# Final residual and expert sums moved from VectorE to TensorE identity matmuls accumulating in PSUM, with the last layernorm reading PSUM

A Trainium2 kernel in raw Bass, reviewed for correctness before it was run.

## The reference

~~~python
import numpy as np
import jax
import jax.numpy as jnp
def _softmax(x, axis=-1):
    return jax.nn.softmax(x, axis=axis)
def _gelu(x):
    return jax.nn.gelu(x, approximate=True)
def _silu(x):
    return jax.nn.silu(x)
def _sigmoid(x):
    return jax.nn.sigmoid(x)
def _layernorm(x, axis=-1, eps=1e-05):
    m = jnp.mean(x, axis=axis, keepdims=True)
    v = jnp.var(x, axis=axis, keepdims=True)
    return (x - m) / jnp.sqrt(v + eps)
def _scatter_add(tgt, idx, src, axis=0):
    return tgt.at[idx].add(src)
def _segment_sum(src, seg, n):
    return jax.ops.segment_sum(src, seg, n)
kernel_name = 'mk_decoder_postln_d1_seqx_r8_f85116'
def setup_inputs(seed: int=0):
    np.random.seed(seed)
    _w = jnp.asarray
    def _rec_inputs():
        import jax
        import jax.numpy as jnp
        _rk = jax.random.key(seed)
        x = 7.22e-05 + 1 * jax.random.normal(jax.random.fold_in(_rk, 1), (16, 128, 128), jnp.float32)
        _lenS = 128 - jax.random.randint(jax.random.fold_in(_rk, 7), (16,), 0, max(1, 128 // 4) + 1, jnp.int32)
        _lenS2 = 120 - jax.random.randint(jax.random.fold_in(_rk, 8), (16,), 0, max(1, 120 // 4) + 1, jnp.int32)
        _ctx_1024P = jax.random.normal(jax.random.fold_in(_rk, 11), (16, 16, 128), jnp.float32)
        _ctx_1024c = jax.random.dirichlet(jax.random.fold_in(_rk, 511), 0.3 * jnp.ones((16,), jnp.float32), (16, 120))
        _ctx_1024t = jnp.einsum('bsk,bkd->bsd', _ctx_1024c, _ctx_1024P)
        _ctx_1024t = _ctx_1024t * jax.lax.rsqrt(jnp.mean(jnp.square(_ctx_1024t)) + 1e-12) * 0.953939
        ctx_1024 = -0.000514642 + 1.00011 * (_ctx_1024t + 0.3 * jax.random.normal(jax.random.fold_in(_rk, 611), (16, 120, 128), jnp.float32))
        return (x, ctx_1024)
    x, ctx_1024 = _rec_inputs()
    def _L0_attn_setup():
        import jax, jax.numpy as jnp
        import numpy as np
        D_MODEL = 128
        NUM_HEADS = 16
        HEAD_DIM = D_MODEL // NUM_HEADS
        BATCH = 4
        SEQ = 256
        def circulant(x, c, b):
            d = c.shape[0]
            y = jnp.fft.irfft(jnp.fft.rfft(x, axis=-1) * jnp.fft.rfft(c), n=d, axis=-1)
            return y + b
        key = jax.random.key(seed)
        ks = jax.random.split(key, 9)
        scale = 1.0 / np.sqrt(D_MODEL)
        inp = {'x': jax.random.normal(ks[0], (BATCH, SEQ, D_MODEL), dtype=jnp.float32), 'wq_c': jax.random.normal(ks[1], (D_MODEL,), dtype=jnp.float32) * scale, 'wq_b': jnp.zeros((D_MODEL,), dtype=jnp.float32), 'wk_c': jax.random.normal(ks[2], (D_MODEL,), dtype=jnp.float32) * scale, 'wk_b': jnp.zeros((D_MODEL,), dtype=jnp.float32), 'wv_c': jax.random.normal(ks[3], (D_MODEL,), dtype=jnp.float32) * scale, 'wv_b': jnp.zeros((D_MODEL,), dtype=jnp.float32), 'wo_c': jax.random.normal(ks[4], (D_MODEL,), dtype=jnp.float32) * scale, 'wo_b': jnp.zeros((D_MODEL,), dtype=jnp.float32)}
        return inp
    _L0_attn_all = _L0_attn_setup()
    _L0_attn_in = {k: v for k, v in _L0_attn_all.items() if k in ('wq_c', 'wq_b', 'wk_c', 'wk_b', 'wv_c', 'wv_b', 'wo_c', 'wo_b')}
    del _L0_attn_all
    def _L0_xattn_setup():
        import jax, jax.numpy as jnp
        import numpy as np
        B, L_ENC, L_DEC, D = (16, 64, 128, 128)
        key = jax.random.key(seed)
        k1, k2, k3, k4, k5, k6 = jax.random.split(key, 6)
        encoder_hc = jax.random.normal(k1, (B, L_ENC, D), dtype=jnp.float32)
        decoder_hq = jax.random.normal(k2, (B, L_DEC, D), dtype=jnp.float32)
        w_sim = jax.random.normal(k3, (3 * D,), dtype=jnp.float32) * 0.02
        b_sim = jax.random.normal(k4, (1,), dtype=jnp.float32) * 0.02
        W_qv = jax.random.normal(k5, (4 * D, D), dtype=jnp.float32) * 0.02
        b_qv = jax.random.normal(k6, (D,), dtype=jnp.float32) * 0.02
        return {'encoder_hc': encoder_hc, 'decoder_hq': decoder_hq, 'w_sim': w_sim, 'b_sim': b_sim, 'W_qv': W_qv, 'b_qv': b_qv}
    _L0_xattn_all = _L0_xattn_setup()
    _L0_xattn_in = {k: v for k, v in _L0_xattn_all.items() if k in ('w_sim', 'b_sim', 'W_qv', 'b_qv')}
    del _L0_xattn_all
    def _L0_ffn_setup():
        import jax, jax.numpy as jnp
        import numpy as np
        ALPHA = 1.702
        LIMIT = 7.0
        TOPK = 2
        D, I, E = (128, 256, 8)
        B, S = (2, 256)
        def swiglu(x):
            g = x[..., ::2]
            l = x[..., 1::2]
            g = jnp.minimum(g, LIMIT)
            l = jnp.clip(l, -LIMIT, LIMIT)
            return g * jax.nn.sigmoid(ALPHA * g) * (l + 1.0)
        key = jax.random.key(seed)
        ks = jax.random.split(key, 16)
        sc = 0.02
        n = lambda k, shape, s=sc: jax.random.normal(k, shape, dtype=jnp.float32) * s
        return {'x': jax.random.normal(ks[0], (B, S, D), dtype=jnp.float32), 'gate_w': n(ks[1], (E, D)), 'gate_b': n(ks[2], (E,)), 'w1': n(ks[3], (E, D, 2 * I)), 'b1': n(ks[4], (E, 2 * I)), 'w3': n(ks[5], (E, D, 2 * I)), 'b3': n(ks[6], (E, 2 * I)), 'w2': n(ks[7], (E, I, D)), 'b2': n(ks[8], (E, D)), 'sw1': n(ks[9], (D, 2 * I)), 'sb1': n(ks[10], (2 * I,)), 'sw3': n(ks[11], (D, 2 * I)), 'sb3': n(ks[12], (2 * I,)), 'sw2': n(ks[13], (I, D)), 'sb2': n(ks[14], (D,))}
    _L0_ffn_all = _L0_ffn_setup()
    _L0_ffn_in = {k: v for k, v in _L0_ffn_all.items() if k in ('gate_w', 'gate_b', 'w1', 'b1', 'w3', 'b3', 'w2', 'b2', 'sw1', 'sb1', 'sw3', 'sb3', 'sw2', 'sb2')}
    del _L0_ffn_all
    return {'x': x, 'ctx_1024': ctx_1024, 'L0_attn_wq_c': _L0_attn_in['wq_c'], 'L0_attn_wq_b': _L0_attn_in['wq_b'], 'L0_attn_wk_c': _L0_attn_in['wk_c'], 'L0_attn_wk_b': _L0_attn_in['wk_b'], 'L0_attn_wv_c': _L0_attn_in['wv_c'], 'L0_attn_wv_b': _L0_attn_in['wv_b'], 'L0_attn_wo_c': _L0_attn_in['wo_c'], 'L0_attn_wo_b': _L0_attn_in['wo_b'], 'L0_xattn_w_sim': _L0_xattn_in['w_sim'], 'L0_xattn_b_sim': _L0_xattn_in['b_sim'], 'L0_xattn_W_qv': _L0_xattn_in['W_qv'], 'L0_xattn_b_qv': _L0_xattn_in['b_qv'], 'L0_ffn_gate_w': _L0_ffn_in['gate_w'], 'L0_ffn_gate_b': _L0_ffn_in['gate_b'], 'L0_ffn_w1': _L0_ffn_in['w1'], 'L0_ffn_b1': _L0_ffn_in['b1'], 'L0_ffn_w3': _L0_ffn_in['w3'], 'L0_ffn_b3': _L0_ffn_in['b3'], 'L0_ffn_w2': _L0_ffn_in['w2'], 'L0_ffn_b2': _L0_ffn_in['b2'], 'L0_ffn_sw1': _L0_ffn_in['sw1'], 'L0_ffn_sb1': _L0_ffn_in['sb1'], 'L0_ffn_sw3': _L0_ffn_in['sw3'], 'L0_ffn_sb3': _L0_ffn_in['sb3'], 'L0_ffn_sw2': _L0_ffn_in['sw2'], 'L0_ffn_sb2': _L0_ffn_in['sb2']}
def reference(x, ctx_1024, L0_attn_wq_c, L0_attn_wq_b, L0_attn_wk_c, L0_attn_wk_b, L0_attn_wv_c, L0_attn_wv_b, L0_attn_wo_c, L0_attn_wo_b, L0_xattn_w_sim, L0_xattn_b_sim, L0_xattn_W_qv, L0_xattn_b_qv, L0_ffn_gate_w, L0_ffn_gate_b, L0_ffn_w1, L0_ffn_b1, L0_ffn_w3, L0_ffn_b3, L0_ffn_w2, L0_ffn_b2, L0_ffn_sw1, L0_ffn_sb1, L0_ffn_sw3, L0_ffn_sb3, L0_ffn_sw2, L0_ffn_sb2):
    import jax
    import jax.numpy as jnp
    def _L0_attn_ref(x, wq_c, wq_b, wk_c, wk_b, wv_c, wv_b, wo_c, wo_b):
        import jax, jax.numpy as jnp
        import numpy as np
        D_MODEL = 128
        NUM_HEADS = 16
        HEAD_DIM = D_MODEL // NUM_HEADS
        BATCH = 4
        SEQ = 256
        def circulant(x, c, b):
            d = c.shape[0]
            y = jnp.fft.irfft(jnp.fft.rfft(x, axis=-1) * jnp.fft.rfft(c), n=d, axis=-1)
            return y + b
        bs, seq_len, dm = x.shape
        Q = circulant(x, wq_c, wq_b)
        K = circulant(x, wk_c, wk_b)
        V = circulant(x, wv_c, wv_b)
        Q = Q.reshape(bs, seq_len, NUM_HEADS, HEAD_DIM)
        K = K.reshape(bs, seq_len, NUM_HEADS, HEAD_DIM)
        V = V.reshape(bs, seq_len, NUM_HEADS, HEAD_DIM)
        scale = HEAD_DIM ** (-0.5)
        attn_logits = jnp.einsum('bqhd,bkhd->bhqk', Q, K) * scale
        attn_weights = jax.nn.softmax(attn_logits, axis=-1)
        out_heads = jnp.einsum('bhqk,bkhd->bqhd', attn_weights, V)
        out_merge = out_heads.reshape(bs, seq_len, dm)
        out = circulant(out_merge, wo_c, wo_b)
        return out
    def _L0_xattn_ref(encoder_hc, decoder_hq, w_sim, b_sim, W_qv, b_qv):
        import jax, jax.numpy as jnp
        import numpy as np
        B, L_ENC, L_DEC, D = (16, 64, 128, 128)
        d = encoder_hc.shape[-1]
        w1, w2, w3 = (w_sim[:d], w_sim[d:2 * d], w_sim[2 * d:])
        Sim = (encoder_hc @ w1)[:, :, None] + (decoder_hq @ w2)[:, None, :] + jnp.einsum('bid,bjd->bij', encoder_hc * w3, decoder_hq) + b_sim[0]
        A = jax.nn.softmax(Sim, axis=2)
        hq_hat = jnp.einsum('bij,bjd->bid', A, decoder_hq)
        Batt = jax.nn.softmax(jnp.max(Sim, axis=2), axis=1)
        hc_bar = jnp.einsum('bi,bid->bd', Batt, encoder_hc)[:, None, :]
        hc_hat = jnp.broadcast_to(hc_bar, encoder_hc.shape)
        feats = jnp.concatenate([encoder_hc, hq_hat, encoder_hc * hq_hat, encoder_hc * hc_hat], axis=-1)
        hcq = feats @ W_qv + b_qv
        return hcq
    def _L0_ffn_ref(x, gate_w, gate_b, w1, b1, w3, b3, w2, b2, sw1, sb1, sw3, sb3, sw2, sb2):
        import jax, jax.numpy as jnp
        import numpy as np
        ALPHA = 1.702
        LIMIT = 7.0
        TOPK = 2
        D, I, E = (128, 256, 8)
        B, S = (2, 256)
        def swiglu(x):
            g = x[..., ::2]
            l = x[..., 1::2]
            g = jnp.minimum(g, LIMIT)
            l = jnp.clip(l, -LIMIT, LIMIT)
            return g * jax.nn.sigmoid(ALPHA * g) * (l + 1.0)
        b, s, d = x.shape
        xt = x.reshape(-1, d)
        scores = jax.nn.softmax(xt @ gate_w.T, axis=-1)
        biased = scores + gate_b
        _, idx = jax.lax.top_k(biased, TOPK)
        weights = jnp.take_along_axis(scores, idx, axis=-1)
        comb = (weights[..., None] * jax.nn.one_hot(idx, E, dtype=xt.dtype)).sum(1)
        def body(acc, p):
            ew1, eb1, ew3, eb3, ew2, eb2, ce = p
            h = swiglu((xt @ ew1 + eb1) * (xt @ ew3 + eb3))
            return (acc + ce[:, None] * (h @ ew2 + eb2), None)
        routed, _ = jax.lax.scan(body, jnp.zeros_like(xt), (w1, b1, w3, b3, w2, b2, comb.T))
        shared = swiglu((xt @ sw1 + sb1) * (xt @ sw3 + sb3)) @ sw2 + sb2
        return (routed + shared).reshape(b, s, d)
    x = _layernorm(x + _L0_attn_ref(x, L0_attn_wq_c, L0_attn_wq_b, L0_attn_wk_c, L0_attn_wk_b, L0_attn_wv_c, L0_attn_wv_b, L0_attn_wo_c, L0_attn_wo_b), axis=-1)
    x = _layernorm(x + _L0_xattn_ref(x, ctx_1024, L0_xattn_w_sim, L0_xattn_b_sim, L0_xattn_W_qv, L0_xattn_b_qv), axis=-1)
    x = _layernorm(x + _L0_ffn_ref(x, L0_ffn_gate_w, L0_ffn_gate_b, L0_ffn_w1, L0_ffn_b1, L0_ffn_w3, L0_ffn_b3, L0_ffn_w2, L0_ffn_b2, L0_ffn_sw1, L0_ffn_sb1, L0_ffn_sw3, L0_ffn_sb3, L0_ffn_sw2, L0_ffn_sb2), axis=-1)
    return x
_drawn_inputs = setup_inputs
def setup_inputs(seed=0):
    import zlib
    import numpy as np
    out = dict(_drawn_inputs(seed))
    spreads = {'L0_attn_wq_b': (0.0, 0.527),
     'L0_attn_wk_b': (0.0, 2.0),
     'L0_attn_wv_b': (0.0, 0.1),
     'L0_attn_wo_b': (0.0, 0.1)}
    factors = {'L0_ffn_gate_w': 8.0,
     'L0_ffn_gate_b': 8.0,
     'L0_ffn_w1': 8.0,
     'L0_ffn_b1': 8.0,
     'L0_ffn_w3': 8.0,
     'L0_ffn_b3': 8.0,
     'L0_ffn_w2': 8.0,
     'L0_ffn_b2': 61.405,
     'L0_ffn_sw1': 6.867,
     'L0_ffn_sb1': 8.0,
     'L0_ffn_sw3': 6.936,
     'L0_ffn_sb3': 8.0,
     'L0_ffn_sw2': 6.859,
     'L0_ffn_sb2': 22.896}
    for name, (base, spread) in spreads.items():
        noise = np.random.default_rng([zlib.crc32(name.encode()), seed]).standard_normal(out[name].shape)
        drawn = base * np.exp(spread * noise) if base else spread * noise
        out[name] = jnp.asarray(drawn.astype(out[name].dtype))
    for name, factor in factors.items():
        out[name] = (out[name] * factor).astype(out[name].dtype)
    return out
~~~

## The kernel before

This version passed the check below.

Parts that the change does not touch are left out, as marked.

~~~python
from contextlib import ExitStack
import numpy as np
import concourse.bass as bass
from concourse import mybir
F32 = mybir.dt.float32
F32R = mybir.dt.float32r
BF16 = mybir.dt.bfloat16
I32 = mybir.dt.int32
ALU = mybir.AluOpType
ACT = mybir.ActivationFunctionType
AX = mybir.AxisListType
P = 128
B = 16
D = 128
NC = 120
NC1 = NC + 1
H, HD = 16, 8
E = 8
I2, I = 512, 256
G4 = 4
NG = B // G4
U = 4
HG = H // U
RQ = 3 * HD
RM = RQ + 2
SCALE = float(HD) ** -0.5
EPS = 1e-5
ALPHA, LIMIT = 1.702, 7.0
BIG = 1e30
SG = 2
NA = B - G4 * SG
NR = (2 * B * P + E * (P - 1)) // P
NE = (2 * (NG - 1) * G4 * P - E * (P - 1)) // P
NT = NR + NA
BROWS = ((E + 1) * I2 // P, (E + 1) * I2 // P, (E + 1) * D // P)
LEAD = 7
GROUP_STEPS = {-4: 0, -3: 1, 0: 2}
FIRST_SLOT, LAST_SLOT = -G4 * U - 4, 72
EARLY = (7,)
MIDDLE = (5, 6)
PREP_SLOT = -11
X_SLOTS = {-7: 1, 1: 2, 9: 3}
SHARED_SLOT, SHARED_SLOTS = 25, 18
PAD_LOAD = 9
LAST_ROUTING = {6: (0,), 7: (1, 2), 8: (3, 4), 9: (5,), 10: (6, 7), 11: (8,)}
LAST_COUNT, LAST_TILES, LAST_TABLE = 10, 12, 13
RING = 4
XW = D + 2
CAP = B * P + P
DUMMY = E * CAP
TOKENS = B * P
SMALL = 10
COUNT_STEP, ROUTE_STEPS = 7, 10
HALVE_SLOTS = {14: E, **{36 + e: e for e in range(E)}}
UP_SLOTS = {**{15 + 4 * e: e for e in range(E - 2)}, 62: E - 2, 63: E - 1}
DOWN_SLOTS = {13 + 4 * k: (2 * k, 2 * k + 1) for k in range(E // 2)}
ROUTE_SLOT = 25
SCATTER_SLOT = ROUTE_SLOT + ROUTE_STEPS
FFN_SLOT = 67
EARLY_TILES = ROUTE_SLOT + G4 * U * (NG - 2) + ROUTE_STEPS - 1
def decoder_layer(nc, x, ctx_1024, wq_c, wq_b, wk_c, wk_b, wv_c, wv_b, wo_c, wo_b, w_sim, b_sim, W_qv, b_qv,
                  gate_w, gate_b, w1, b1, w3, b3, w2, b2, sw1, sb1, sw3, sb3, sw2, sb2, out):
    circ_scr = nc.dram_tensor("circ_scr", (4, 2 * D), F32)
    bias_scr = nc.dram_tensor("bias_scr", (3, sum(BROWS), P), BF16)
    parts_scr = nc.dram_tensor("parts_scr", (NG, 2, H, 3, HD, G4 * P), F32)
    xs = nc.dram_tensor("xs", (DUMMY + P, XW), F32)
    ys = nc.dram_tensor("ys", (2 * TOKENS + RING * P, D), F32)
    ctx = ExitStack()
    with ctx:
        def sb(name, shape, dt=F32):
            return ctx.enter_context(nc.sbuf_tensor(name, shape, dt))
        def ps(name, shape):
            return ctx.enter_context(nc.psum_tensor(name, shape, F32))
        def sem(name):
            return ctx.enter_context(nc.semaphore(name))
# ... lines 76 to 110 left out
        X = sb("X", [P, B, D])
        X2 = sb("X2", [P, B, XW])
        X2T = sb("X2T", [P, 2, P])
        XT = sb("XT", [P, 2, G4 * P])
# ... lines 115 to 121 left out
        PT = sb("PT", [P, 4, HG * P])
# ... lines 123 to 129 left out
        XB = sb("XB", [P, 2, D])
        R = sb("R", [P, 2, D])
# ... lines 132 to 146 left out
        A = sb("A", [P, 2, NC1])
        AT = sb("AT", [NC1, 2, P])
# ... lines 149 to 183 left out
        row_of = sb("row_of", [1, NR], I32)
        XR = sim_add[:].rearrange("p b j -> p (b j)")[:, 0:RING * XW].rearrange("p (r x) -> p r x", r=RING)
        row_dest = sb("row_dest", [P, 2 * RING], I32)
        row_weight = sb("row_weight", [P, 2 * RING])
        spare = sb("spare", [P, 2 * RING])
        XH = sb("XH", [P, 2, 3 * P])
        up1, prod = PT[:, 0:2, :], PT[:, 2:4, :]
        gclip, lclip = XT[:, 0, :].rearrange("p (q n) -> p q n", q=2), XT[:, 1, :].rearrange("p (q n) -> p q n", q=2)
        after_v = Vz[:].rearrange("p b g j c -> p (b g j c)")
        th, gate = (after_v[:, k * 2 * I:(k + 1) * 2 * I].rearrange("p (q n) -> p q n", q=2) for k in range(2))
        hid = sb("hid", [P, 2, I])
        hidT = [hid[:].rearrange("p k n -> p (k n)"), W1[:, (E - 2) * I2:(E - 1) * I2]]
        b1_col, b3_col = sb("b1_col", [P, 2, 2]), sb("b3_col", [P, 2, 2])
        x2_of = [W[:, (E - 1) * I2:E * I2] for W in (W1, W3)]
        lin_g, lin_l = XH[:].rearrange("p k n -> p (k n)")[:, 0:G4 * P], PT[:, 3, :]
        YO = sim_rhs[:].rearrange("p b j -> p (b j)")[:, 0:RING * D].rearrange("p (r x) -> p r x", r=RING)
        Z = X
        Y = [t[:].bitcast(F32).rearrange("p k j (c n) -> p (k j c) n", n=D) for t in (Qst, Kst)]
        S = PT
        after_r = R[:].rearrange("p k d -> p (k d)")
        stats3 = after_r[:, 0:6 * B].rearrange("p (b o) -> p b o", o=6)
        meanvar3 = after_r[:, 6 * B:8 * B].rearrange("p (b o) -> p b o", o=2)
        vareps3 = sb("vareps3", [P, B])
        rstd3 = sb("rstd3", [P, B])
        shift3 = sb("shift3", [P, B])
        pS = ps("pS", [P, 2, 512])
        pT = ps("pT", [P, 2, 512])
        pO = ps("pO", [P, 512])
        pM = ps("pM", [P, 512])
        pX = ps("pX", [P, 2, 512])
        s_x = [sem(f"s_x{g}") for g in range(NG)]
        s_circw = sem("s_circw")
        s_circ = sem("s_circ")
        s_small = sem("s_small")
        s_qkb = sem("s_qkb")
        s_ctx = sem("s_ctx")
        s_biasf = sem("s_biasf")
# ... lines 221 to 255 left out
        inv_sb, attn_sb = sem("inv_sb"), sem("attn_sb")
        o_ps, r_sb, mv_sb, ve_sb, rs_sb, x1_sb = (sem(n) for n in ("o_ps", "r_sb", "mv_sb", "ve_sb", "rs_sb", "x1_sb"))
        x1T_ps, x1T_sb, x1b_sb = sem("x1T_ps"), sem("x1T_sb"), sem("x1b_sb")
        sim_ps, nm_sb, ae_sb, ai_sb, a_sb = (sem(n) for n in ("sim_ps", "nm_sb", "ae_sb", "ai_sb", "a_sb"))
        aT_ps, top_sb, be_sb, bi_sb, aT_sb = (sem(n) for n in ("aT_ps", "top_sb", "be_sb", "bi_sb", "aT_sb"))
        hq_ps, hq_sb, hqx_sb = sem("hq_ps"), sem("hq_sb"), sem("hqx_sb")
        hc_ps, hc_sb, wx_sb = sem("hc_ps"), sem("hc_sb"), sem("wx_sb")
        x2_ps, r2_sb, mv2_sb, ve2_sb, rs2_sb, x2_sb = (sem(n) for n in ("x2_ps", "r2_sb", "mv2_sb", "ve2_sb", "rs2_sb", "x2_sb"))
        x2T_ps, x2T_sb = sem("x2T_ps"), sem("x2T_sb")
        gwT_ps, gwT_sb = sem("gwT_ps"), sem("gwT_sb")
        cT_ps, cT_sb, sr_sb = (sem(n) for n in ("cT_ps", "cT_sb", "sr_sb"))
        bias_step = sem("bias_step")
        w2_half = sem("w2_half")
        lg_ps, lg_sb, rt, rlog_sb, rexp_sb, picked, cnt_ps, cnt_sb, slots_sb, tab_sb, pad_sb, marked = (
            sem(n) for n in ("lg_ps", "lg_sb", "rt", "rlog_sb", "rexp_sb", "picked", "cnt_ps", "cnt_sb", "slots_sb", "tab_sb", "pad_sb", "marked"))
        t_ps, xh_sb, a_ps, b_ps, up1_sb, prod_sb = (sem(n) for n in ("t_ps", "xh_sb", "a_ps", "b_ps", "up1_sb", "prod_sb"))
        g_sb, lin_gate_sb, th_sb, h_sb, y_ps, y_sb = (sem(n) for n in ("g_sb", "lin_gate_sb", "th_sb", "h_sb", "y_ps", "y_sb"))
        meta_sb, spare_sb = sem("meta_sb"), sem("spare_sb")
        f1_sb, f2_sb, f3_sb, fs_sb, fm_sb, fv_sb, fr_sb, fo_sb, fo2_sb = (
            sem(n) for n in ("f1_sb", "f2_sb", "f3_sb", "fs_sb", "fm_sb", "fv_sb", "fr_sb", "fo_sb", "fo2_sb"))
        block = ctx.enter_context(nc.Block())
        def chain_steps(n):
            t, j = n // U, n % U
            found = [(t - 2, 4 + j)] + ([(t - 3, 8)] if j == 0 else [])
            if j:
                found.append((t - 1, j))
            return [(b, k) for b, k in found if 0 <= b < B]
        def group_step(n):
            for g in range(NG):
                if n - G4 * U * (g - 1) in GROUP_STEPS:
                    return g, GROUP_STEPS[n - G4 * U * (g - 1)]
            return None
        def logit_bank(b):
            return pM[:, 0:E] if b < B - 2 else pX[:, b % 2, 0:E]
        def count_bank(g):
            return pM[:, 0:2 * G4 * E] if g < NG - 1 else pX[:, 1, 0:2 * G4 * E]
        def shared_batch(pos):
            return G4 * SG + pos
        def shared_use(n):
            g, i = divmod(n - SHARED_SLOT, SHARED_SLOTS)
            return (g, i // 2) if 0 <= g < SG and i % 2 == 0 else None
        def x2T(b):
            return x2_of[b // G4][:, qcols(b)] if b < G4 * SG else X2T[:, b % 2, :]
        def scat_sem(g):
            return s_scat_last if g == NG - 1 else s_scat
        def qcols(b):
            return slice((b % G4) * P, (b % G4 + 1) * P)
        @block.sync
        def _(sp):
            for k, c in enumerate((wq_c, wk_c, wv_c, wo_c)):
                sp.dma_start(circ_scr.ap()[k].rearrange("(r n) -> r n", r=2),
                             bass.AP(c.tensor, 0, [[0, 2], [1, D]])).then_inc(s_circw, 16)
            def load_x(g):
                sp.dma_start(X[:, G4 * g:G4 * g + G4, :], x[G4 * g:G4 * g + G4].rearrange("b s d -> s b d")).then_inc(s_x[g], 16)
            load_x(0)
# ... lines 311 to 448 left out
            for g in range(NG):
                for k in range(2):
                    sp.dma_start(Y[k][:, g * G4:(g + 1) * G4, :],
                                 ys.ap()[k * TOKENS + g * G4 * P:k * TOKENS + (g + 1) * G4 * P, :].rearrange(
                                     "(b s) d -> s b d", s=P)).then_inc(s_y[g], 16)
            for g in range(NG):
                sp.wait_ge(fo_sb, g + 1)
                if g == NG - 1:
                    sp.wait_ge(fo2_sb, 1)
                sp.dma_start(out[g * G4:(g + 1) * G4].rearrange("b s d -> s b d"), Z[:, g * G4:(g + 1) * G4, :]).then_inc(s_out, 16)
            sp.wait_ge(s_out, 16 * NG)
        @block.gpsimd
        def _(pool):
            pool.memset(bsim[:], 0.0).then_inc(c_zero, 1)
            pool.memset(ident[:], 0.0).then_inc(c_ident, 1)
            pool.memset(ctx_sb[0:1], 0.0).then_inc(c_pad, 1)
            pool.memset(flip, 0.0).then_inc(c_flip, 1)
# ... lines 466 to 526 left out
            def add_shared(g):
# ... lines 528 to 531 left out
                pool.tensor_tensor(Z[:, g * G4:(g + 1) * G4, :], Z[:, g * G4:(g + 1) * G4, :], X2[:, g * G4:(g + 1) * G4, 0:D],
                                   ALU.add).then_inc(f1_sb, 1)
            for n in range(FIRST_SLOT, LAST_SLOT + 1):
                for b, k in chain_steps(n):
# ... lines 536 to 608 left out
            for g in range(NG):
                here = slice(g * G4, (g + 1) * G4)
                mean, var = (meanvar3[:, here, i:i + 1].rearrange("p b o -> p (b o)") for i in range(2))
                pool.wait_ge(fm_sb, G4 * (g + 1))
                pool.tensor_scalar(vareps3[:, here], var, EPS, None, ALU.add).then_inc(fv_sb, 1)
                pool.tensor_scalar(shift3[:, here], mean, -1.0, None, ALU.mult).then_inc(fv_sb, 1)
                pool.wait_ge(fv_sb, 2 * g + 1)
                pool.tensor_tensor(rstd3[:, here], vareps3[:, here], neg_half[:].to_broadcast([P, G4]), ALU.pow).then_inc(fr_sb, 1)
                pool.wait_ge(fr_sb, 2 * g + 1)
                pool.wait_ge(fv_sb, 2 * g + 2)
                pool.tensor_tensor(shift3[:, here], shift3[:, here], rstd3[:, here], ALU.mult).then_inc(fr_sb, 1)
        @block.scalar
        def _(act):
            def context(q):
                act.wait_ge(cT_ps, q + 1)
                act.wait_ge(sr_sb, q + 1)
                act.activation(sim_add[:, 4 * q:4 * q + 4, :], pX[:, q % 2, 0:4 * NC1].rearrange("p (b j) -> p b j", b=4)[:, :, 1:NC1],
                               ACT.Identity, bias=bsim[:], scale=wsim[:, 1:2]).then_inc(cT_sb, 1)
            def group(g, k):
                if k == 0:
                    act.wait_ge(xT_ps, g + 1)
                    if g >= 2:
                        act.wait_ge(v_ps, G4 * (g - 1))
                    act.copy(XT[:, g % 2, :], pM[:]).then_inc(xT_sb, 1)
                else:
                    i = k - 1
# ... lines 635 to 641 left out
            def exps(u):
                act.wait_ge(sT_ps, u + 1)
                if u >= 3:
                    act.wait_ge(pv_ps, u - 2)
                act.activation(PT[:, u % 3, :], pT[:, 0, :], ACT.Exp, scale=SCALE).then_inc(p_sb, 1)
            def chain(b, k):
                p = b % 2
# ... lines 649 to 672 left out
            def shared_up(g, i):
                c, step = i // 4, i % 4
                done = 9 * g + i
                if i == 8:
                    act.wait_ge(f_ps, done + 1)
                    act.copy(Z[:, g * G4:(g + 1) * G4, :].rearrange("p b d -> p (b d)"), pT[:, 1, :]).then_inc(f_out, 1)
                elif step == 0:
                    if g == 0 and c == 0:
# ... lines 681 to 683 left out
                    act.wait_ge(f_ps, done + 1)
                    act.activation(lin_g, pT[:, 1, :], ACT.Identity, bias=b1_col[:, c, 0:1], scale=1.0).then_inc(f_out, 1)
                elif step == 2:
                    act.wait_ge(f_g, 2 * g + c + 1)
# ... lines 688 to 690 left out
                    act.wait_ge(f_ps, done + 1)
                    act.activation(lin_l, pT[:, 1, :], ACT.Identity, bias=b1_col[:, c, 1:2], scale=1.0).then_inc(f_out, 1)
            def copy_logits(b):
                act.wait_ge(lg_ps, b + 1)
                act.copy(logit[:, b, :], logit_bank(b)).then_inc(lg_sb, 1)
            def front(n):
                early = [c for c in chain_steps(n) if c[1] in EARLY]
                late = [c for c in chain_steps(n) if c[1] not in EARLY]
                if n >= -3 and n % U == 1 and (n + 3) // U < B:
                    b = (n + 3) // U
                    act.wait_ge(mxT_ps, b + 1)
                    if b >= 2:
                        act.wait_ge(s_maxrow[b % 2], 2 * 16 * (b // 2))
                    act.copy(maxT[:, b % 2, :], pM[0:2 * H, 0:P]).then_inc(mxT_sb, 1)
                for b, k in early:
                    chain(b, k)
# ... lines 707 to 714 left out
                if shared_use(n - 1):
                    shared_up(*shared_use(n - 1))
            def tile(m, p, i, first=False, tanh=True, up=True, y=True):
                act.wait_ge(t_ps, m + 2)
                if first:
# ... lines 720 to 725 left out
                if up:
                    act.wait_ge(a_ps, m + 1)
                    act.copy(up1[:, p, :], pS[:, p, :]).then_inc(up1_sb, 1)
                if y:
                    act.wait_ge(y_ps, m - 1)
                    if not 0 <= i < NR:
                        act.copy(Z[:, shared_batch(m - 2), :], pM[:, 0:D]).then_inc(y_sb, 1)
                    else:
                        act.wait_ge(meta_sb, i + 1)
                        if i >= RING:
                            act.wait_ge(s_ysc[i % RING], 16 * (i // RING))
                        k = i % (2 * RING)
                        act.mul(YO[:, i % RING, :], pM[:, 0:D], row_weight[:, k:k + 1]).then_inc(y_sb, 1)
            def tile_static(m):
                tile(m, m % 2, m - 2 - NA, first=m < 2, tanh=1 <= m <= NT, up=0 <= m < NT, y=m >= 2)
            def route_exp(g):
                act.wait_ge(rlog_sb, g + 1)
                act.activation(rexp[:], logit[:, g * G4:(g + 1) * G4, :], ACT.Exp).then_inc(rexp_sb, 1)
            act.wait_ge(c_ident, 2)
            act.copy(ident_r[:], ident[:]).then_inc(c_identr, 1)
            for n in range(FIRST_SLOT, LAST_SLOT + 1):
                if n == PREP_SLOT:
                    act.wait_ge(gwT_ps, 1)
                    act.copy(gwT[:], pX[:, 1, 0:E]).then_inc(gwT_sb, 1)
                    for q in range(4):
                        context(q)
                front(n)
                for g in range(NG - 1):
                    if n == G4 * U * g + ROUTE_SLOT:
                        route_exp(g)
                if n >= FFN_SLOT - 1:
                    tile_static(n - FFN_SLOT)
            copy_logits(B - 1)
            for m in range(LAST_SLOT - FFN_SLOT + 1, NT + 2):
                if 0 in LAST_ROUTING.get(m, ()):
                    route_exp(NG - 1)
                tile_static(m)
            for g in range(NG):
                act.wait_ge(fr_sb, 2 * (g + 1))
                for b in range(g * G4, min((g + 1) * G4, B - 2)):
                    ins = act.activation(Z[:, b, :], S[:, g, (b % G4) * D:(b % G4 + 1) * D], ACT.Identity, bias=shift3[:, b:b + 1],
                                         scale=rstd3[:, b:b + 1])
                ins.then_inc(fo_sb, 1)
        @block.vector
        def _(dve):
            def context(q):
                dve.wait_ge(cT_ps, q + 1)
                dve.tensor_scalar(sim_rhs[:, 4 * q:4 * q + 4, :], pX[:, q % 2, 0:4 * NC1].rearrange("p (b j) -> p b j", b=4)[:, :, 1:NC1],
                                  wsim[:, 2:3], wsim[:, 0:1], ALU.mult, ALU.add).then_inc(sr_sb, 1)
            def group(g, k):
                if k:
                    i = k - 1
                    dve.wait_ge(hi_sb, 2 * g + i + 1)
                    dve.scalar_tensor_tensor(out=qk_lo[:, i, :], in0=pM[:], scalar=qk_bias[:, i:i + 1],
                                             in1=qk_hi[:, i, :].bitcast(F32), op0=ALU.add, op1=ALU.subtract).then_inc(lo_sb, 1)
            def values(b):
                dve.wait_ge(v_ps, b + 1)
                if b == 0:
                    dve.wait_ge(c_v, 1)
                if b >= 2:
                    dve.wait_ge(pv_ps, U * (b - 1))
                to = bass.AP(Vz, (b % 2) * HG * U * 32, [[2 * HG * U * 32, P], [U * 32, HG], [32 + HD, U], [1, HD]])
                dve.tensor_tensor(to, pM[:, 0:D].rearrange("p (g j d) -> p g j d", g=HG, j=U),
                                  bv_row[:].rearrange("p (g j d) -> p g j d", g=HG, j=U), ALU.add).then_inc(v_sb, 1)
            def row_max(u):
                b, j = u // U, u % U
                dve.wait_ge(s_ps, u + 1)
                dve.tensor_reduce(out=negmax[:, b % 2, HG * j:HG * (j + 1)],
                                  in_=pS[:, u % 2, :].rearrange("p (g k) -> p g k", g=HG), axis=AX.X, op=ALU.max,
                                  negate=True).then_inc(max_sb, 1)
                if j == U - 1:
# ... lines 797 to 812 left out
            def norm_stats(b, src, st, mv, s_src, s_mv):
                p = b % 2
                dve.wait_ge(s_src, b + 1)
                dve.bn_stats(st[:, p, :], src[:, p, :]).then_inc(s_mv, 1)
                dve.wait_ge(s_mv, 2 * b + 1)
                dve.bn_aggr(mv[:, p, :], st[:, p, :]).then_inc(s_mv, 1)
# ... lines 819 to 907 left out
            def tile(i, p):
                dve.wait_ge(b_ps, i + 1)
                dve.wait_ge(up1_sb, i + 1)
                dve.tensor_tensor(prod[:, p, :], pT[:, p, :], up1[:, p, :], ALU.mult).then_inc(prod_sb, 1)
                dve.wait_ge(prod_sb, i + 1)
                dve.tensor_scalar(gclip[:, p, :], prod[:, p, 0:I2:2], LIMIT, None, ALU.min).then_inc(g_sb, 1)
# ... lines 914 to 920 left out
            steps_done = [0]
            def link(ins):
                steps_done[0] += 1
                ins.then_inc(rt, 1)
                dve.wait_ge(rt, steps_done[0])
            def over_e(t):
# ... lines 927 to 931 left out
            def largest(g):
                dve.wait_ge(lg_sb, G4 * (g + 1))
                if g:
                    dve.wait_ge(rexp_sb, g)
                here = logit[:, g * G4:(g + 1) * G4, :]
                link(dve.tensor_reduce(out=rtop[:], in_=here, axis=AX.X, op=ALU.max))
                dve.tensor_tensor(here, here, over_e(rtop), ALU.subtract).then_inc(rlog_sb, 1)
            def choose_a(src):
                link(dve.tensor_reduce(out=rtop[:], in_=src[:], axis=AX.X, op=ALU.max))
# ... lines 941 to 956 left out
            def first_rows(g):
# ... lines 958 to 960 left out
                for c in range(G4):
                    link(dve.tensor_tensor(first_row[:, c + 1, :], first_row[:, c, :], bank[:, 1, c, :], ALU.add))
                dve.tensor_tensor(cand[:], bank[:, 0], first_row[:, 0:G4, :], ALU.add).then_inc(cnt_sb, 1)
            def choice_rows(g):
                dve.wait_ge(cnt_sb, g + 1)
                link(dve.tensor_tensor(picked_of[:], pick[:], over_k(cand), ALU.mult))
                link(dve.tensor_reduce(out=slot_f[:], in_=picked_of[:], axis=AX.X, op=ALU.add))
# ... lines 968 to 987 left out
            def late_tiles():
# ... lines 989 to 992 left out
                link(dve.tensor_tensor(step[:], start[:, 1:E + 1], start[:, 0:E], ALU.subtract))
            def tile_table(first, n):
                link(dve.tensor_tensor(past[:, 0:n], iota_t[:, 0:n].rearrange("p (t o) -> p t o", o=1).to_broadcast([1, n, E]),
                                       bass.AP(tiles_cum, 0, [[E, 1], [0, n], [1, E]]), ALU.is_ge))
                link(dve.tensor_reduce(out=tab_f[:, 0:n], in_=past[:, 0:n], axis=AX.X, op=ALU.add))
                link(dve.tensor_scalar(expert_of[:, NA + first:NA + first + n], tab_f[:, 0:n], float(E - 1), None, ALU.min))
                link(dve.tensor_tensor(past_step[:, 0:n], past[:, 0:n], bass.AP(step, 0, [[E, 1], [0, n], [1, E]]), ALU.mult))
                link(dve.tensor_reduce(out=row_f[:, 0:n], in_=past_step[:, 0:n], axis=AX.X, op=ALU.add))
                link(dve.scalar_tensor_tensor(out=row_f[:, 0:n], in0=row_f[:, 0:n], scalar=start[0:1, 0:1], in1=iota_rows[:, 0:n],
                                              op0=ALU.add, op1=ALU.add))
                dve.tensor_scalar(row_of[:, first:first + n], row_f[:, 0:n], float(DUMMY), None, ALU.min).then_inc(tab_sb, 1)
            def routing(g, k):
                if k == 0:
                    largest(g)
                elif k == 1:
                    softmax_and_bias(g)
                elif k == 2:
                    choose_a(biased)
                elif k == 3:
                    choose_b(0)
                    link(dve.scalar_tensor_tensor(out=biased[:], in0=pick[:, 0], scalar=-BIG, in1=biased[:], op0=ALU.mult,
                                                  op1=ALU.add))
                elif k == 4:
                    choose_a(biased)
                elif k == 5:
                    choose_b(1)
                    dve.tensor_tensor(both[:], pick[:, 0], pick[:, 1], ALU.add).then_inc(picked, 1)
                elif k == 6:
                    weights(g)
                elif k == COUNT_STEP:
                    first_rows(g)
                elif k == COUNT_STEP + 1:
                    choice_rows(g)
            def sum_choices(g):
                here = slice(g * G4, (g + 1) * G4)
                dve.wait_ge(s_y[g], 32)
                dve.tensor_tensor(S[:, g, :].rearrange("p (b d) -> p b d", b=G4), Y[0][:, here, :], Y[1][:, here, :],
                                  ALU.add).then_inc(f2_sb, 1)
            def final_sums(g):
                here = slice(g * G4, (g + 1) * G4)
                sums = S[:, g, :].rearrange("p (b d) -> p b d", b=G4)
                dve.wait_ge(f2_sb, g + 1)
                dve.wait_ge(f1_sb, g + 1)
                dve.tensor_tensor(sums, sums, Z[:, here, :], ALU.add).then_inc(f3_sb, 1)
                dve.wait_ge(f3_sb, g + 1)
                for c in range(G4):
                    dve.bn_stats(stats3[:, g * G4 + c, :], sums[:, c, :]).then_inc(fs_sb, 1)
                if g + 1 < NG:
                    sum_choices(g + 1)
                for c in range(G4):
                    dve.wait_ge(fs_sb, g * G4 + c + 1)
                    dve.bn_aggr(meanvar3[:, g * G4 + c, :], stats3[:, g * G4 + c, :]).then_inc(fm_sb, 1)
            dve.memset(Kdiag[:].bitcast(F32), 0.0).then_inc(c_kdiag, 1)
            dve.wait_ge(circ_ps, 1)
            dve.tensor_copy(circ[:].rearrange("p k n -> p (k n)"), pX[:, 0, :]).then_inc(circ_sb, 1)
            dve.memset(Vz[:], 0.0).then_inc(c_v, 1)
            for n in range(FIRST_SLOT, LAST_SLOT + 1):
                if n == PREP_SLOT:
                    dve.wait_ge(s_small, 16 * SMALL)
                    for q in range(4):
                        context(q)
                front(n)
                for g in range(NG - 1):
                    if n == G4 * U * g + ROUTE_SLOT and g == 0:
                        dve.wait_ge(c_pool, 4)
                    routing(g, n - G4 * U * g - ROUTE_SLOT)
                if shared_use(n - 1):
                    shared_products(*shared_use(n - 1))
                if n == EARLY_TILES:
                    early_tiles()
                if n == EARLY_TILES + 1:
                    tile_table(0, NE)
                if n >= FFN_SLOT + 1:
                    tile(n - FFN_SLOT - 1, (n - FFN_SLOT - 1) % 2)
            for m in range(LAST_SLOT - FFN_SLOT + 1, NT + 1):
                for k in LAST_ROUTING.get(m, ()):
                    routing(NG - 1, k)
                    if k == COUNT_STEP + 1:
                        padding_rows()
                if m == LAST_TILES:
                    late_tiles()
                if m == LAST_TABLE:
                    tile_table(NE, NR - NE)
                tile(m - 1, (m - 1) % 2)
            sum_choices(0)
            for g in range(NG):
                final_sums(g)
            dve.wait_ge(fr_sb, 2 * NG)
            for b in range(B - 2, B):
                ins = dve.tensor_scalar(Z[:, b, :], S[:, NG - 1, (b % G4) * D:(b % G4 + 1) * D], rstd3[:, b:b + 1], shift3[:, b:b + 1],
                                        ALU.mult, ALU.add)
            ins.then_inc(fo2_sb, 1)
        @block.tensor
        def _(pe):
            issued = {"qk": 0, "v": 0, "x": 0, "m": 0, "l": 0, "c": 0}
            def projections_free():
                for s, k in ((xT_sb, "x"), (lo_sb, "qk"), (v_sb, "v"), (mxT_sb, "m"), (lg_sb, "l"), (cnt_sb, "c")):
                    if issued[k]:
                        pe.wait_ge(s, issued[k])
            def group(g, k):
                projections_free()
                if k == 0:
                    pe.wait_ge(s_x[g], 16)
                    pe.wait_ge(c_ident, 2)
                    for c in range(G4):
                        mm = pe.transpose(pM[:, c * P:(c + 1) * P], X[:, g * G4 + c, :], ident[:])
                    mm.then_inc(xT_ps, 1)
                    issued["x"] += 1
                else:
                    if g == 0 and k == 1:
                        pe.wait_ge(s_circ, 16)
                        pe.wait_ge(c_flip, 2)
                        pe.matmul(pX[:, 0, :], flip, hankel.rearrange("p k n -> p (k n)"), start=True, stop=True).then_inc(circ_ps, 1)
                        pe.wait_ge(circ_sb, 1)
                    pe.wait_ge(xT_sb, g + 1)
                    pe.matmul(pM[:], circ[:, k - 1, :], XT[:, g % 2, :], start=True, stop=True).then_inc(qk_ps, 1)
                    issued["qk"] += 1
            def values(b):
                projections_free()
                pe.matmul(pM[:, 0:D], XT[:, (b // G4) % 2, qcols(b)], circ[:, 2, :], start=True, stop=True).then_inc(v_ps, 1)
                issued["v"] += 1
            def scores(u):
# ... lines 1115 to 1130 left out
            def weighted_values(u):
# ... lines 1132 to 1142 left out
                for hg in range(HG):
                    mm = pe.matmul(pO[32 * hg:32 * hg + 32, P:2 * P], head_ones[:, j, :], PT[:, u % 3, hg * P:(hg + 1) * P],
                                   start=False, stop=(j == U - 1), skip_group_check=True)
                mm.then_inc(pv_ps, 1)
            def max_transposes(b):
                projections_free()
                pe.wait_ge(mx_parts, 2 * (b + 1))
                if b == 0:
                    pe.wait_ge(c_identr, 1)
                pe.matmul(pM[:, 0:P], max_pad[:], ident_r[:], start=True, stop=True).then_inc(mxT_ps, 1)
                issued["m"] += 1
            def logits(b):
# ... lines 1155 to 1159 left out
            def counts(g):
# ... lines 1161 to 1164 left out
                else:
                    pe.wait_ge(lg_sb, B)
                picks = both[:].rearrange("p b e -> p (b e)")
                pe.matmul(count_bank(g)[:, 0:G4 * E], before[:], picks, start=True, stop=True)
                pe.matmul(count_bank(g)[:, G4 * E:2 * G4 * E], ones[:], picks, start=True, stop=True).then_inc(cnt_ps, 1)
            def chain(b, k):
                p = b % 2
# ... lines 1172 to 1178 left out
                elif k == 2:
                    pe.wait_ge(x1_sb, b + 1)
                    pe.transpose(pX[:, p, 0:P], X1[:, p, :], ident[:]).then_inc(x1T_ps, 1)
                elif k == 3:
                    pe.wait_ge(x1T_sb, b + 1)
                    pe.wait_ge(sr_sb, 4)
                    pe.matmul(pX[:, p, 0:NC], X1T[:, p, :], sim_rhs[:, b, :], start=True, stop=False)
                    pe.matmul(pX[:, p, 0:NC], ones[:], sim_add[:, b, :], start=False, stop=True).then_inc(sim_ps, 1)
                elif k == 4:
                    pe.wait_ge(a_sb, b + 1)
                    pe.transpose(pX[0:NC1, p, 0:P], A[:, p, :], ident[:]).then_inc(aT_ps, 1)
                elif k == 5:
                    pe.wait_ge(aT_sb, b + 1)
# ... lines 1192 to 1198 left out
                elif k == 7:
# ... lines 1200 to 1202 left out
                    pe.matmul(pX[:, p, 0:D], hqT[:, p, :], wqv[:, 1, :], start=False, stop=False)
                    pe.matmul(pX[:, p, 0:D], hq_x[:, p, :], wqv[:, 2, :], start=False, stop=True).then_inc(x2_ps, 1)
                elif k == 8:
                    pe.wait_ge(x2_sb, b + 1)
                    pe.transpose(pX[:, p, 0:P], X2[:, b, 0:D], ident[:]).then_inc(x2T_ps, 1)
            def front(n):
                steps = chain_steps(n)
# ... lines 1210 to 1238 left out
            def shared(g, i):
# ... lines 1240 to 1245 left out
                if i == 8:
# ... lines 1247 to 1251 left out
                    for c in range(G4):
# ... lines 1253 to 1256 left out
                        mm = pe.matmul(here, bias_rows[:, 2, :], bias3[:, E * D:(E + 1) * D], start=False, stop=True)
                    mm.then_inc(f_ps, 1)
                else:
                    c, step = i // 4, i % 4
# ... lines 1261 to 1263 left out
            def tile(m, p, rows, loaded, e_up, e_y, hidden=True, up=True, y=True):
# ... lines 1265 to 1273 left out
                if rows is not None:
                    mm = pe.transpose(pO[:, 2 * P:3 * P], rows, ident[:])
                mm.then_inc(t_ps, 1)
                def product(bank, W, k, done, free):
                    if m >= 2:
                        pe.wait_ge(free, m - 1)
# ... lines 1280 to 1304 left out
            for n in range(FIRST_SLOT, LAST_SLOT + 1):
                if n == PREP_SLOT:
                    pe.wait_ge(s_small, 16 * SMALL)
                    pe.transpose(pX[:, 1, 0:E], gw_sb[:], ident[0:E, 0:E]).then_inc(gwT_ps, 1)
                    pe.wait_ge(c_pad, 1)
                    pe.wait_ge(s_ctx, 16)
                    for q in range(4):
# ... lines 1312 to 1315 left out
                        for c in range(4):
                            mm = pe.transpose(pX[:, q % 2, c * NC1:(c + 1) * NC1], ctx_sb[:, 4 * q + c, :], ident[0:NC1, 0:NC1])
                        mm.then_inc(cT_ps, 1)
                front(n)
                if n == FFN_SLOT - 1:
# ... lines 1321 to 1325 left out
                    pe.wait_ge(s_w_up, 16 * 2 * (E - 2))
                    pe.wait_ge(s_w_last, 16 * 2 * 2)
                    pe.wait_ge(s_w_down, 16 * E)
                    pe.wait_ge(w2_half, E + 1)
                    pe.wait_ge(s_bias3, 48)
                    pe.wait_ge(c_bias, 4)
                if n >= FFN_SLOT - 1:
                    tile_static(n - FFN_SLOT)
            logits(B - 1)
            experts = {}
            for m in range(LAST_SLOT - FFN_SLOT + 1, NT + 2):
                if m == LAST_COUNT:
                    counts(NG - 1)
                if m in (NA, NA + NE):
                    pe.wait_ge(tab_sb, 1 if m == NA else 2)
                if NA <= m < NA + NR:
                    experts[m] = expert(m)
                tile_static(m, e_up=experts.get(m, E), e_y=experts.get(m - 2, E))
_INS = ["x", "ctx_1024", "L0_attn_wq_c", "L0_attn_wq_b", "L0_attn_wk_c", "L0_attn_wk_b", "L0_attn_wv_c", "L0_attn_wv_b",
        "L0_attn_wo_c", "L0_attn_wo_b", "L0_xattn_w_sim", "L0_xattn_b_sim", "L0_xattn_W_qv", "L0_xattn_b_qv",
        "L0_ffn_gate_w", "L0_ffn_gate_b", "L0_ffn_w1", "L0_ffn_b1", "L0_ffn_w3", "L0_ffn_b3", "L0_ffn_w2", "L0_ffn_b2",
        "L0_ffn_sw1", "L0_ffn_sb1", "L0_ffn_sw3", "L0_ffn_sb3", "L0_ffn_sw2", "L0_ffn_sb2"]
def kernel(**inputs):
    import concourse.bacc as _bacc
    from concourse.bass_utils import run_bass_kernel_spmd as _run
    nc = _bacc.Bacc("TRN2", target_bir_lowering=False, num_devices=1)
    arrays, args = {}, []
    for name in _INS:
        a = np.ascontiguousarray(inputs[name])
        arrays[f"in_{name}"] = a
        args.append(nc.dram_tensor(f"in_{name}", a.shape, mybir.dt.from_np(a.dtype), kind="ExternalInput").ap())
    args.append(nc.dram_tensor("out_0", (B, P, D), F32, kind="ExternalOutput").ap())
    decoder_layer(nc, *args)
    r = _run(nc, [arrays], core_ids=[0])
    return r.results[0]["out_0"]
~~~

## The change

The tail of the kernel adds three terms per token: shared expert output plus residual (`Z`), and the two routed outputs `Y[0]` and `Y[1]`. This version lets the idle TensorE form that sum with fp32 identity matmuls, starting each group from `Z` while the `ys` loads are still in flight and adding the two `Y` terms when they land. VectorE then only takes statistics, and ScalarE and VectorE normalise straight out of PSUM. Ten small matmuls keep TensorE busy between the two phases.

~~~diff
--- before.py
+++ after.py
@@ -198,9 +198,8 @@
         lin_g, lin_l = XH[:].rearrange("p k n -> p (k n)")[:, 0:G4 * P], PT[:, 3, :]
         YO = sim_rhs[:].rearrange("p b j -> p (b j)")[:, 0:RING * D].rearrange("p (r x) -> p r x", r=RING)
         Z = X
         Y = [t[:].bitcast(F32).rearrange("p k j (c n) -> p (k j c) n", n=D) for t in (Qst, Kst)]
-        S = PT
         after_r = R[:].rearrange("p k d -> p (k d)")
         stats3 = after_r[:, 0:6 * B].rearrange("p (b o) -> p b o", o=6)
         meanvar3 = after_r[:, 6 * B:8 * B].rearrange("p (b o) -> p b o", o=2)
         vareps3 = sb("vareps3", [P, B])
@@ -270,10 +269,10 @@
             sem(n) for n in ("lg_ps", "lg_sb", "rt", "rlog_sb", "rexp_sb", "picked", "cnt_ps", "cnt_sb", "slots_sb", "tab_sb", "pad_sb", "marked"))
         t_ps, xh_sb, a_ps, b_ps, up1_sb, prod_sb = (sem(n) for n in ("t_ps", "xh_sb", "a_ps", "b_ps", "up1_sb", "prod_sb"))
         g_sb, lin_gate_sb, th_sb, h_sb, y_ps, y_sb = (sem(n) for n in ("g_sb", "lin_gate_sb", "th_sb", "h_sb", "y_ps", "y_sb"))
         meta_sb, spare_sb = sem("meta_sb"), sem("spare_sb")
-        f1_sb, f2_sb, f3_sb, fs_sb, fm_sb, fv_sb, fr_sb, fo_sb, fo2_sb = (
-            sem(n) for n in ("f1_sb", "f2_sb", "f3_sb", "fs_sb", "fm_sb", "fv_sb", "fr_sb", "fo_sb", "fo2_sb"))
+        f1_sb, f3_sb, fs_sb, fm_sb, fv_sb, fr_sb, fo_sb, fo2_sb = (
+            sem(n) for n in ("f1_sb", "f3_sb", "fs_sb", "fm_sb", "fv_sb", "fr_sb", "fo_sb", "fo2_sb"))
         block = ctx.enter_context(nc.Block())
         def chain_steps(n):
             t, j = n // U, n % U
             found = [(t - 2, 4 + j)] + ([(t - 3, 8)] if j == 0 else [])
@@ -288,8 +287,18 @@
         def logit_bank(b):
             return pM[:, 0:E] if b < B - 2 else pX[:, b % 2, 0:E]
         def count_bank(g):
             return pM[:, 0:2 * G4 * E] if g < NG - 1 else pX[:, 1, 0:2 * G4 * E]
+        def sum_bank(b):
+            g, c = divmod(b, G4)
+            if g == NG - 1 and c >= 2:
+                return pT[:, 0, (c - 2) * D:(c - 1) * D]
+            return (pX, pS)[g // 2][:, g % 2, c * D:(c + 1) * D]
+        def sum_pieces(g):
+            first = g * G4
+            if g < NG - 1:
+                return [((pX, pS)[g // 2][:, g % 2, :], slice(first, first + G4))]
+            return [(pS[:, 1, 0:2 * D], slice(first, first + 2)), (pT[:, 0, 0:2 * D], slice(first + 2, first + G4))]
         def shared_batch(pos):
             return G4 * SG + pos
         def shared_use(n):
             g, i = divmod(n - SHARED_SLOT, SHARED_SLOTS)
@@ -762,9 +771,9 @@
                 tile_static(m)
             for g in range(NG):
                 act.wait_ge(fr_sb, 2 * (g + 1))
                 for b in range(g * G4, min((g + 1) * G4, B - 2)):
-                    ins = act.activation(Z[:, b, :], S[:, g, (b % G4) * D:(b % G4 + 1) * D], ACT.Identity, bias=shift3[:, b:b + 1],
+                    ins = act.activation(Z[:, b, :], sum_bank(b), ACT.Identity, bias=shift3[:, b:b + 1],
                                          scale=rstd3[:, b:b + 1])
                 ins.then_inc(fo_sb, 1)
         @block.vector
         def _(dve):
@@ -1022,24 +1031,12 @@
                 elif k == COUNT_STEP:
                     first_rows(g)
                 elif k == COUNT_STEP + 1:
                     choice_rows(g)
-            def sum_choices(g):
-                here = slice(g * G4, (g + 1) * G4)
-                dve.wait_ge(s_y[g], 32)
-                dve.tensor_tensor(S[:, g, :].rearrange("p (b d) -> p b d", b=G4), Y[0][:, here, :], Y[1][:, here, :],
-                                  ALU.add).then_inc(f2_sb, 1)
-            def final_sums(g):
-                here = slice(g * G4, (g + 1) * G4)
-                sums = S[:, g, :].rearrange("p (b d) -> p b d", b=G4)
-                dve.wait_ge(f2_sb, g + 1)
-                dve.wait_ge(f1_sb, g + 1)
-                dve.tensor_tensor(sums, sums, Z[:, here, :], ALU.add).then_inc(f3_sb, 1)
+            def final_stats(g):
                 dve.wait_ge(f3_sb, g + 1)
                 for c in range(G4):
-                    dve.bn_stats(stats3[:, g * G4 + c, :], sums[:, c, :]).then_inc(fs_sb, 1)
-                if g + 1 < NG:
-                    sum_choices(g + 1)
+                    dve.bn_stats(stats3[:, g * G4 + c, :], sum_bank(g * G4 + c)).then_inc(fs_sb, 1)
                 for c in range(G4):
                     dve.wait_ge(fs_sb, g * G4 + c + 1)
                     dve.bn_aggr(meanvar3[:, g * G4 + c, :], stats3[:, g * G4 + c, :]).then_inc(fm_sb, 1)
             dve.memset(Kdiag[:].bitcast(F32), 0.0).then_inc(c_kdiag, 1)
@@ -1073,14 +1070,13 @@
                     late_tiles()
                 if m == LAST_TABLE:
                     tile_table(NE, NR - NE)
                 tile(m - 1, (m - 1) % 2)
-            sum_choices(0)
             for g in range(NG):
-                final_sums(g)
+                final_stats(g)
             dve.wait_ge(fr_sb, 2 * NG)
             for b in range(B - 2, B):
-                ins = dve.tensor_scalar(Z[:, b, :], S[:, NG - 1, (b % G4) * D:(b % G4 + 1) * D], rstd3[:, b:b + 1], shift3[:, b:b + 1],
+                ins = dve.tensor_scalar(Z[:, b, :], sum_bank(b), rstd3[:, b:b + 1], shift3[:, b:b + 1],
                                         ALU.mult, ALU.add)
             ins.then_inc(fo2_sb, 1)
         @block.tensor
         def _(pe):
@@ -1340,8 +1336,22 @@
                     pe.wait_ge(tab_sb, 1 if m == NA else 2)
                 if NA <= m < NA + NR:
                     experts[m] = expert(m)
                 tile_static(m, e_up=experts.get(m, E), e_y=experts.get(m - 2, E))
+            pe.wait_ge(cnt_sb, NG)
+            pe.wait_ge(lg_sb, B)
+            for g in range(NG):
+                pe.wait_ge(f1_sb, g + 1)
+                for bank, here in sum_pieces(g):
+                    pe.matmul(bank, ident[:], Z[:, here, :], start=True, stop=False)
+            for _ in range(10):
+                pe.matmul(pM[:, D:2 * D], ones[:], ones[:], start=True, stop=True)
+            for g in range(NG):
+                pe.wait_ge(s_y[g], 32)
+                for bank, here in sum_pieces(g):
+                    pe.matmul(bank, ident[:], Y[0][:, here, :], start=False, stop=False)
+                    mm = pe.matmul(bank, ident[:], Y[1][:, here, :], start=False, stop=True)
+                mm.then_inc(f3_sb, 1)
 _INS = ["x", "ctx_1024", "L0_attn_wq_c", "L0_attn_wq_b", "L0_attn_wk_c", "L0_attn_wk_b", "L0_attn_wv_c", "L0_attn_wv_b",
         "L0_attn_wo_c", "L0_attn_wo_b", "L0_xattn_w_sim", "L0_xattn_b_sim", "L0_xattn_W_qv", "L0_xattn_b_qv",
         "L0_ffn_gate_w", "L0_ffn_gate_b", "L0_ffn_w1", "L0_ffn_b1", "L0_ffn_w3", "L0_ffn_b3", "L0_ffn_w2", "L0_ffn_b2",
         "L0_ffn_sw1", "L0_ffn_sb1", "L0_ffn_sw3", "L0_ffn_sb3", "L0_ffn_sw2", "L0_ffn_sb2"]
~~~

## The check

The check is the build for the chip, then a run in the instruction-level simulator with its race detector on. The run must end, and the outputs must be finite and agree with the reference within bounds. The ways it can end:

A. it passes
B. a data race: two accesses to the same memory (SBUF, PSUM or DRAM) that nothing orders, a PSUM bank conflict among them
C. a semaphore race: a wait that different increments can meet, or an increment or clear that is not ordered with a wait and can change what the wait sees
D. deadlock or hang: instructions wait on each other for ever, whether the build finds the cycle, the simulator stops, or the run times out
E. NaN or inf turns up in an output or on the way
F. wrong values: finite, but they differ from the reference by more than the check allows
G. a read of memory that was never written or still holds another tile's data, or an access out of bounds
H. the build refuses the kernel: no space, an operand or instruction that the hardware rules do not allow, or a check of the builder such as low-precision accumulation
I. the chip stops the program with an error

## The review, before the run

**Bank map.** `sum_bank` and `sum_pieces` agree. Group 0 is `pX[:,0]`, group 1 is `pX[:,1]` and group 2 is `pS[:,0]`. Group 3 is `pS[:,1,0:2D]` for batches 12–13 and `pT[:,0,0:2D]` for batches 14–15. These are five distinct banks with one accumulation group each, so no `start=True` clears another open group's written bits (the Trainium skill's PSUM page makes the clear bank-wide).

**Earlier readers of those banks.**
- `pX`: the last users are `logit_bank(14)`, `logit_bank(15)` and `count_bank(3)`. `pe.wait_ge(lg_sb, B)` and `pe.wait_ge(cnt_sb, NG)` cover them. In the visible code, `cand` is the last read of the count bank and carries the `cnt_sb` increment.
- `pS`: ScalarE's `up1` copy precedes VectorE's `prod` through `up1_sb`. `prod` leads to the hidden activations, which TensorE must receive before its last hidden transposes and y product. The order is transitive.
- `pT[:,0]`: the last `prod` read is ordered by the same path.

**Readers of the sums.** `f3_sb` rises once per group on the last `Y[1]` matmul, four in all, against `dve.wait_ge(f3_sb, g + 1)`. Group 3 increments only after both pieces, and matmuls complete in order. ScalarE reads group g after `fr_sb`, which follows `fm_sb` and so all of VectorE's `bn_stats` reads of that group. At the end ScalarE reads `pS[:,1]` while VectorE reads `pT[:,0]`. The split of group 3 avoids a bank conflict there.

**Z reuse.** ScalarE and VectorE overwrite `Z` only after `fr_sb`. That follows `f3_sb`, and every Z matmul precedes the first `Y` matmul in TensorE order. Output stores still wait on `fo_sb` and `fo2_sb`.

**Counts.** `s_y[g]` gets two DMAs of 16, and TensorE waits for 32. `f1_sb` is awaited as 1 to 4, as VectorE did before. `f2_sb` has no remaining use in the shown code. No cycle is visible: the SP loads and the pool's `add_shared` do not depend on the new TensorE work.

**Operands and numerics.** `ident` and `X` already meet in fp32 transposes, so the dtypes match. Each piece is at most 512 fp32 columns, one bank. The moving operand is `[P,4,128]` and the output `[P,512]`. Element counts match, but other visible matmuls flatten such operands first, so a strict shape check is a small risk. Identity products reproduce fp32 values and only the addition order changes. An identity matmul would spread a NaN across partitions, but every `Y` row is written, because each token has two choices. `bn_stats` and `activation` may read PSUM.

**Least trusted place.** This is `pe.matmul(pM[:, D:2*D], ones[:], ones[:], ...)`. The last routed tile's y sits in `pM[:, 0:D]`, and ScalarE reads it with `act.mul(YO..., pM[:, 0:D], ...)`, incrementing `y_sb` to NT = 47. The added code does not wait for that value. `f1_sb` may depend only on the first eight shared outputs, depending on where the pool calls `add_shared`.

The columns differ but the bank is the same, and the skill's PSUM page says disjoint columns of one bank still collide. In time the gap is wide. The Z matmuls are four groups of 512 fp32 columns, and at fp32's slower rate they take roughly 3 µs. ScalarE's 128-column read takes about a quarter of a microsecond after `y_ps`. An actual overlap is therefore unlikely. A detector that demands a semaphore order per bank would object unless `add_shared(3)` follows the last `y_sb` wait. A `pe.wait_ge(y_sb, NT)`, or a target in `pT[:,1]`, would have closed this.

Deadlock, unwritten reads and wrong values have no concrete candidate. The pass forecast rests on the bank test needing byte overlap or real overlap, or on the pool's order covering it.

Chances: A 55%, B 31%, C 1%, D 2%, E 1%, F 2%, G 2%, H 5%, I 1%.

Forecast: A.

## The result

The version failed with a data race.

~~~text
PsumBankConflict: PSUM bank conflict (core 0): Activation READ(pM) and the earlier PE WRITE(pM) both use PSUM bank 5, partitions 0-31, and nothing orders them: the earlier instruction is PE instruction #1449 and engine Activation is only synchronized with PE instructions through #1440. Two engines may not access one 2048-byte PSUM bank within the same 32-partition quadrant at the same time, reads included and whether or not their bytes overlap (here partitions 0-127 on PE and 0-127 on Activation): the bank is one single-ported RAM per partition and the hardware does not arbitrate. On trn2 the NEFF runs to completion and NRT reports TRAINIUM_NC_ERROR_TYPE_PSUM_COLLISION (NRT_EXEC_COMPLETED_WITH_ERR, code 1004), a colliding read can return corrupted data and a colliding Activation or DVE write is mostly dropped; measured for every pairing of a PE write, an Activation read or write and a DVE read or write in one block, clean across quadrants and across banks. Order the two with a semaphore wait, or put them on different banks. (neuron-cc's scheduler fences such pairs, in a pass concourse does not run; Tile serializes the accesses to each PSUM bank.)
Prior Instruction I-9365 :  PE Matmult out=[dt.float32@pM_set+128:[[512, 128], [1, 128]]] in=[dt.float32@ones_set:[[128, 128], [1, 128]], dt.float32@ones_set:[[128, 128], [1, 128]]] start_tensor_calc=True stop_tensor_calc=True tile_size=(128, 128) tile_position=(0, 0) 
Current Instruction I-3168 : ACT Activation wait:S[s_ysc2]>=144 out=[dt.float32@sim_rhs_set+256:[[1920, 128], [1, 128]]] in=[dt.float32@pM_set:[[512, 128], [1, 128]], 0, dt.float32@row_weight_set+6:[[8, 128], [1, 1]], 0] func=ActivationFunctionType.Identity  update:S[y_sb]++1
~~~

## The repair

A later version passed the same check. Against the failing version:

~~~diff
--- before.py
+++ after.py
@@ -1338,19 +1338,19 @@
                     experts[m] = expert(m)
                 tile_static(m, e_up=experts.get(m, E), e_y=experts.get(m - 2, E))
             pe.wait_ge(cnt_sb, NG)
             pe.wait_ge(lg_sb, B)
             for g in range(NG):
                 pe.wait_ge(f1_sb, g + 1)
                 for bank, here in sum_pieces(g):
                     pe.matmul(bank, ident[:], Z[:, here, :], start=True, stop=False)
             for _ in range(10):
-                pe.matmul(pM[:, D:2 * D], ones[:], ones[:], start=True, stop=True)
+                pe.matmul(pT[:, 1, 0:D], ones[:], ones[:], start=True, stop=True)
             for g in range(NG):
                 pe.wait_ge(s_y[g], 32)
                 for bank, here in sum_pieces(g):
                     pe.matmul(bank, ident[:], Y[0][:, here, :], start=False, stop=False)
                     mm = pe.matmul(bank, ident[:], Y[1][:, here, :], start=False, stop=True)
                 mm.then_inc(f3_sb, 1)
 _INS = ["x", "ctx_1024", "L0_attn_wq_c", "L0_attn_wq_b", "L0_attn_wk_c", "L0_attn_wk_b", "L0_attn_wv_c", "L0_attn_wv_b",
         "L0_attn_wo_c", "L0_attn_wo_b", "L0_xattn_w_sim", "L0_xattn_b_sim", "L0_xattn_W_qv", "L0_xattn_b_qv",
         "L0_ffn_gate_w", "L0_ffn_gate_b", "L0_ffn_w1", "L0_ffn_b1", "L0_ffn_w3", "L0_ffn_b3", "L0_ffn_w2", "L0_ffn_b2",
~~~

## Why

**The fault.** The new filler loop writes `pe.matmul(pM[:, D:2 * D], ones[:], ones[:], start=True, stop=True)` into a bank that ScalarE may still be reading. With `NR` = 39, `NA` = 8 and `NT` = 47, the ScalarE tile loop ends at m = 48. There `tile_static` passes i = m - 2 - NA = 38, the last routed tile.

That trip runs `act.mul(YO[:, i % RING, :], pM[:, 0:D], row_weight[:, k:k + 1])`. The message matches it. The wait `S[s_ysc2]>=144` is 16 * (38 // 4) = 144 on slot 38 % 4 = 2. The output offset 256 is slot 2 of 128 columns. `row_weight_set+6` is 38 % 8 = 6.

Counting banks in order of allocation gives `pS` 0–1, `pT` 2–3, `pO` 4, `pM` 5 and `pX` 6–7. So `pM` is the bank 5 of the message.

**What orders the two, and what does not.** ScalarE's read waits for `y_ps`, so it follows the last y product. It takes no later signal from TensorE, and the tool says so: it is synchronised "only" through #1440, while the filler is #1449. In the other direction, the value that marks the end of this read is `y_sb` = 47 (trips m = 2 to 48). Before the filler, the added TensorE code waits for `cnt_sb`, `lg_sb` and `f1_sb` only.

`lg_sb` reaches `B` at `copy_logits(B - 1)`, which ScalarE executes before its last tile loop. `cnt_sb` comes from VectorE's routing. `f1_sb` follows `Z`, whose shared batches ScalarE finishes at m = 9, the last trip with i below 0. The pool's own waits in `add_shared` are left out, but the message shows that they do not supply the order.

The columns are disjoint (0–127 against 128–255), and nobody reads the filler's result. The conflict is over the bank, not over bytes. Before the change, the code shown had no TensorE write to `pM` behind the last y product.

**The repair.** One line changes: the filler now writes `pT[:, 1, 0:D]`. With it TensorE no longer writes `pM` after the last y product, so the last ScalarE read has the bank to itself without any new wait. This cures the conflict and does not merely hide it.

The new target is free. `pT[:, 1]` is a separate bank from `pT[:, 0]`, which holds half of group 3's sum, and no `sum_bank` uses it. Its last reader among the tiles is VectorE's `prod` at p = 1, tile 45. That product leads through the hidden activations to y products that TensorE issues before the filler. Some of the waits on that path are left out, but the version passed the check.

Everything else stayed as it was: the `sum_bank` map, the Z and Y identity matmuls, the `f3_sb` counts, and the readers of the sums. None of it caused the message.

**Not settled.** The message does not say which of the ten filler matmuls #1449 is. It calls the PE write the earlier one, but does not give the times at which the two instructions ran or whether they overlapped. A wait for `y_sb` at `NT` before the filler should also order the pair (not run), but would hold the filler back until the read is done.

## On a chip

It would do harm if the filler and the last ScalarE read overlapped in time. The Trainium skill's PSUM page says that two engines on one bank and quadrant collide even at disjoint columns, that the run then ends with status 1004, and that the colliding read mostly returns wrong data, which here would be the last routed tile's output. Whether they would overlap on silicon is not shown.

## The review in hindsight

The review named the cause, the two instructions, the missing `y_sb` wait and even the repair's target `pT[:,1]`, and then forecast A with B at 31%.

The step that failed is "The pass forecast rests on the bank test needing byte overlap or real overlap, or on the pool's order covering it." The check runs a race detector, and the question put to such a pair is whether a semaphore orders it. A guess at the time between them closes nothing.

The guess was also incomplete. "ScalarE's 128-column read takes about a quarter of a microsecond after `y_ps`" treats `y_ps` as the read's only gate. The visible code adds `act.wait_ge(meta_sb, i + 1)` and `act.wait_ge(s_ysc[i % RING], 16 * (i // RING))`. For i = 38 the second is a wait for 144 on `s_ysc[2]`, which is counted in 16s as a DMA's semaphore is, so the read can start well after the y product. The figure of 3 µs for the Z matmuls, from "fp32's slower rate", was given without a derivation.

The pool's order could not be read, since `add_shared`'s waits are left out. The unproven order should have counted against passing. The remaining checks held: the repaired version keeps all of those lines and passes.

## What to carry to other kernels

When filler or warm-up matmuls are added, treat their output as a real PSUM write. Find every other engine that may still read or write any column of that bank, and name the semaphore value that ends the last such access. Disjoint columns do not help, since the conflict is per bank and 32-partition quadrant. A gap estimated in microseconds is not an order: for example, wait on the semaphore of that last access, or choose a bank whose last access is already ordered before the write. Then check also that no accumulation group is open in the chosen bank, and that later accesses to it are ordered after the filler.
